# A change to a kernel

A Trainium2 kernel in raw Bass. Each change is traced through the code before it is run; then its result is given, and at the end why.

## The inputs

From the reference program:

~~~python
kernel_name = 'mk_gps_d4_gnn_r32_3acf6d'
~~~

The reference program's inputs, by name, type and shape:

~~~text
x: float32 [3125, 256]
src: int32 [50000]
dst: int32 [50000]
edge_weight: float32 [50000]
node_vec: float32 [3125]
L0_gnn_weight: float32 [256, 256]
L0_gnn_bias: float32 [256]
L0_mix_Wq: float32 [256, 256]
L0_mix_bq: float32 [256]
L0_mix_Wk: float32 [256, 256]
L0_mix_bk: float32 [256]
L0_mix_Wv: float32 [256, 256]
L0_mix_bv: float32 [256]
L0_mix_Wo: float32 [256, 256]
L0_mix_bo: float32 [256]
L0_mix_W1: float32 [256, 1024]
L0_mix_b1: float32 [1024]
L0_mix_W2: float32 [1024, 256]
L0_mix_b2: float32 [256]
L0_mix_ln1_g: float32 [256]
L0_mix_ln1_b: float32 [256]
L0_mix_ln2_g: float32 [256]
L0_mix_ln2_b: float32 [256]
L0_ffn_Wr: float32 [256, 8]
L0_ffn_br: float32 [8]
L0_ffn_W1: float32 [8, 256, 256]
L0_ffn_b1: float32 [8, 256]
L0_ffn_g1: float32 [8, 256]
L0_ffn_be1: float32 [8, 256]
L0_ffn_m1: float32 [8, 256]
L0_ffn_v1: float32 [8, 256]
L0_ffn_W2: float32 [8, 256, 256]
L0_ffn_b2: float32 [8, 256]
L0_ffn_g2: float32 [8, 256]
L0_ffn_be2: float32 [8, 256]
L0_ffn_m2: float32 [8, 256]
L0_ffn_v2: float32 [8, 256]
L0_ffn_Wo: float32 [8, 256, 256]
L0_ffn_bo: float32 [8, 256]
L1_gnn_W1: float32 [512, 256]
L1_gnn_a_src1: float32 [1, 4, 128]
L1_gnn_a_dst1: float32 [1, 4, 128]
L1_gnn_b1: float32 [512]
L1_gnn_W2: float32 [256, 512]
L1_gnn_a_src2: float32 [1, 1, 256]
L1_gnn_a_dst2: float32 [1, 1, 256]
L1_gnn_b2: float32 [256]
L1_mix_kln_weight: float32 [8, 1, 32]
L1_mix_kln_bias: float32 [8, 1, 32]
L1_mix_vln_weight: float32 [8, 1, 32]
L1_mix_vln_bias: float32 [8, 1, 32]
L1_ffn_Wr: float32 [256, 8]
L1_ffn_W1s: float32 [256, 1024]
L1_ffn_b1s: float32 [1024]
L1_ffn_W2s: float32 [1024, 256]
L1_ffn_b2s: float32 [256]
L1_ffn_W1p: float32 [8, 256, 1024]
L1_ffn_b1p: float32 [8, 1024]
L1_ffn_W2p: float32 [8, 1024, 256]
L1_ffn_b2p: float32 [8, 256]
L2_gnn_W1: float32 [256, 256]
L2_gnn_a_src1: float32 [4, 64]
L2_gnn_a_dst1: float32 [4, 64]
L2_gnn_b1: float32 [256]
L2_gnn_W2: float32 [256, 256]
L2_gnn_a_src2: float32 [1, 256]
L2_gnn_a_dst2: float32 [1, 256]
L2_gnn_b2: float32 [256]
L2_mix_t: float32 [4]
L2_mix_w_qkv: float32 [256, 384]
L2_mix_mem_kv: float32 [2, 4, 32, 4]
L2_mix_w_out: float32 [128, 256]
L2_mix_b_out: float32 [256]
L2_mix_g_out: float32 [256]
L2_mix_g_pre: float32 [256]
L2_ffn_attention_mask: float32 [8, 1, 1, 128]
L2_ffn_wr: float32 [256, 1]
L2_ffn_br: float32 [1]
L2_ffn_w1: float32 [256, 1024]
L2_ffn_b1: float32 [1024]
L2_ffn_w2: float32 [1024, 256]
L2_ffn_b2: float32 [256]
L3_gnn_gat_w: float32 [256, 256]
L3_gnn_gat_a_src: float32 [4, 64]
L3_gnn_gat_a_tgt: float32 [4, 64]
L3_gnn_gat_b: float32 [256]
L3_gnn_ln_local_g: float32 [256]
L3_gnn_ln_local_b: float32 [256]
L3_gnn_ln_global_g: float32 [256]
L3_gnn_ln_global_b: float32 [256]
L3_gnn_ln2_g: float32 [256]
L3_gnn_ln2_b: float32 [256]
L3_gnn_in_proj_w: float32 [512, 256]
L3_gnn_conv_w: float32 [256, 4]
L3_gnn_conv_b: float32 [256]
L3_gnn_x_proj_w: float32 [48, 256]
L3_gnn_dt_proj_w: float32 [256, 16]
L3_gnn_dt_proj_b: float32 [256]
L3_gnn_A_log: float32 [256, 16]
L3_gnn_D_param: float32 [256]
L3_gnn_out_proj_w: float32 [256, 256]
L3_gnn_wl: float32 [256, 256]
L3_gnn_wg: float32 [256, 256]
L3_gnn_ff1_w: float32 [512, 256]
L3_gnn_ff1_b: float32 [512]
L3_gnn_ff2_w: float32 [256, 512]
L3_gnn_ff2_b: float32 [256]
L3_mix_Wq: float32 [256, 256]
L3_mix_Wk: float32 [256, 256]
L3_mix_Wv: float32 [256, 256]
L3_mix_Wm: float32 [256, 256]
L3_mix_W1: float32 [512, 512]
L3_mix_W2: float32 [512, 256]
L3_mix_g1: float32 [256]
L3_mix_b1: float32 [256]
L3_mix_g2: float32 [256]
L3_mix_b2: float32 [256]
L3_ffn_gate_w: float32 [256, 8]
L3_ffn_gate_b: float32 [8]
L3_ffn_w1: float32 [8, 256, 1024]
L3_ffn_b1: float32 [8, 1024]
L3_ffn_w2: float32 [8, 1024, 256]
L3_ffn_b2: float32 [8, 256]
~~~

## The kernel

This version passes the check below. Parts that the changes do not touch are left out, as marked.

~~~python
from contextlib import ExitStack
import concourse.bass as bass
from concourse import mybir
from concourse.alu_op_type import AluOpType as ALU
F32 = mybir.dt.float32
BF16 = mybir.dt.bfloat16
I32 = mybir.dt.int32
ACT = mybir.ActivationFunctionType
AX = mybir.AxisListType
ts = bass.ts
N = 3125
E = 50000
# ... lines 13 to 20 left out
FE = -(-E // 128)
F = -(-FE // 4) * 4
# ... lines 23 to 26 left out
ET = NG * EB
# ... lines 28 to 49 left out
    def sem(self, name):
        s = self.nc.alloc_semaphore(f"{name}_{self.n}")
        self.sems.append(s)
        return s
# ... lines 54 to 61 left out
    def __init__(self, eng, sem, base=0):
        self.eng, self.sem, self.base, self.n = eng, sem, base, 0
# ... lines 64 to 300 left out
def rows_to_cols(nc, G, rows, M, dst, add=False):
    mo = M // 128
    with Stage(nc) as s:
        turned, out_done = [s.sem(x) for x in ("turned", "out")]
        with nc.Block() as block:
            @block.tensor
            def _(pe):
                pe.sem_inc(turned, U)
                for i in range(T // U):
                    for u in range(U):
                        pe.wait_ge(out_done, i * U + u + 1)
                        for m in range(mo):
                            mm = pe.transpose(G.PS[:, u, m * P:(m + 1) * P], rows[:, i * U + u, ts(m, 128)], G.ident[0:P, 0:P])
# ... lines 314 to 329 left out
def elu_to_cols(nc, G, rows, M, dst):
    mo = M // 128
    with Stage(nc) as s:
# ... lines 333 to 335 left out
        with nc.Block() as block:
            @block.tensor
            def _(pe):
                for t in range(T):
# ... lines 340 to 342 left out
                    for m in range(mo):
                        mm = pe.transpose(PS[:, t % 6, m * P:(m + 1) * P], rows[:, t, ts(m, 128)], G.ident[0:P, 0:P])
# ... lines 345 to 530 left out
def finish(nc, G, src, out):
    with Stage(nc) as s:
        rows = s.sb("rows", [P, T, D])
        by_row = src[:, :, 0:N].rearrange("p m (q t) -> p m q t", t=T)
        stored, turned, out_done = [s.sem(x) for x in ("stored", "turned", "out")]
        def store(eng, j):
            for i in range(j, T // U, 2):
                eng.wait_ge(out_done, (i + 1) * U)
                eng.dma_start(out.rearrange("(p t) d -> p t d", t=T)[:, i * U:(i + 1) * U, :],
                              rows[:, i * U:(i + 1) * U, :]).then_inc(stored, 16)
        with nc.Block() as block:
# ... lines 542 to 558 left out
            def _(v):
                for t in range(T):
                    v.wait_ge(turned, t + 1)
                    v.tensor_copy(rows[:, t, :], G.PS[0:P, t % 6, 0:D]).then_inc(out_done, 1)
def cols_to_rows(nc, G, src, rows, kb=KD):
    with Stage(nc) as s:
        turned, out_done = [s.sem(x) for x in ("turned", "out")]
        with nc.Block() as block:
# ... lines 567 to 576 left out
            def _(v):
                v.sem_inc(out_done, U)
                for i in range(T // U):
                    for u in range(U):
                        t = i * U + u
                        v.wait_ge(turned, U + t + 1)
                        v.tensor_copy(rows[:, ts(t, 1), :].rearrange("p a m -> p (a m)"),
# ... lines 584 to 692 left out
class Spread(Idle):
    def __init__(self, G, s, put, top, far):
        self.G, self.put, self.top, self.far = G, put, top, far
        self.rows = s.sb("token_rows", [P, T, D])
# ... lines 697 to 705 left out
    def vector_first(self, v):
        for t in range(T):
            v.wait_ge(self.turned, t + 1)
            v.tensor_copy(self.rows[:, t, :], self.G.PS[0:P, 6 + t % 2, 0:D]).then_inc(self.copied, 1)
    def gpsimd(self, pool):
        for t in range(T):
            pool.wait_ge(self.copied, t + 1)
            for a in range(self.top):
                pool.indirect_dma_start(self.far[:, :], bass.IndirectOffsetOnAxis(ap=self.put[:, t, a:a + 1], axis=0),
                                        self.rows[:, t, :], None).then_inc(self.moved, 16)
# ... lines 716 to 752 left out
def experts_ffn(nc, G, w1, b1, w2, b2, F, func, n, S, NT, tile_expert):
    MH, RB = F // 128, S // 128
    with Stage(nc) as s:
# ... lines 756 to 764 left out
        rows = lambda of, t: of[ts(t, S), :].rearrange("(a p) d -> p a d", p=128)
        expert = lambda eng, t: t if tile_expert is None else eng.value_load(tile_expert[0:1, ts(t, 1)], min_val=0, max_val=n - 1)
        with nc.Block() as block:
            @block.sync
            def _(sp):
                sp.sem_inc(freed, 2)
                for i in range(NT // 2):
                    for j in range(2):
# ... lines 773 to 775 left out
                        sp.dma_start(X[j][:, :, :], rows(G.slots, t)).then_inc(loaded[j], 16)
# ... lines 777 to 846 left out
            def _(pool):
                for i in range(NT // 2):
                    for j in range(2):
                        t = i * 2 + j
                        pool.wait_ge(y_done, 2 + (t + 1) * RB)
                        pool.dma_start(rows(G.results, t), Y[j][:, :, :]).then_inc(stored[j], 16)
# ... lines 853 to 867 left out
def routed_ffn(nc, G, I, wr, br, experts, n, top, func, S, shared=None):
# ... lines 869 to 893 left out
def bn_ffn(nc, G, I, out, n_exp=8):
# ... lines 895 to 981 left out
                    c(v.tensor_tensor(SH[:, l, :], SH[:, l, :], a("be"), ALU.add))
# ... lines 983 to 1120 left out
def outer_sums(nc, G, Kr, Vr, dst, ksum=None, kb=KD, extra=None, scale=1.0):
    with Stage(nc) as s:
        Z = s.sb("Z", [P, 128])
        S = s.sb("S", [128, kb])
# ... lines 1125 to 1209 left out
def key_value_sums(nc, G, wk, wv, bk, bv, kv, ksum):
    V0, RS = D, 4
    with Stage(nc) as s:
# ... lines 1213 to 1216 left out
        S = s.sb("S", [128, KD])
# ... lines 1218 to 1410 left out
                    pe.matmul(G.PS[:, 1, 0:HID], G.ones[:, :], tr[:, :], start=True, stop=True).then_inc(turned, 1)
                @block.scalar
                def _(act):
                    act.wait_ge(ready, 3)
                    act.activation(R[:, :, 0:HID], R[:, :, 0:HID], ACT.Exp).then_inc(exp_done, 1)
                    act.activation(K, K, ACT.Exp).then_inc(exp_done, 1)
                    act.activation(mem[:, 0, :], mem[:, 0, :], ACT.Exp).then_inc(exp_done, 1)
            outer_sums(nc, G, R[:, :, HID:2 * HID], R[:, :, 2 * HID:3 * HID], ctxm, sums, kb=1,
                       extra=(mem[:, 0, :], mem[:, 1, :]))
            def divide(c, v):
                c(v.tensor_reduce(part[:, :], sums[:, 0, :], AX.X, ALU.max))
                c(v.reciprocal(part[:, :], part[:, :]))
                c(v.tensor_scalar(ctxm[:, 0, :], ctxm[:, 0, :], part[:, 0:1], None, ALU.mult))
                c(v.memset(q[:, :, N:NC], 0.0))
            vec_steps(nc, divide)
            rows_to_cols(nc, G, R[:, :, 0:HID], HID, q)
        attend_cols(nc, G, q, ctxm, None, q, kb=1)
        y = xr
        dense_cols(nc, G, q, 1, p("w_out"), KD, y, bias=G.vec("L2_mix_b_out"))
        rms_cols(nc, G, y, G.xT, G.vec("L2_mix_g_out"), add=G.xT)
        add_cols(nc, flat3(G.xT), flat3(G.xn))
def mix3(nc, G, I):
    p = lambda n: I["L3_mix_" + n]
    with Stage(nc) as s:
        q = s.sb("q", [128, KD, NC])
        linear_attention(nc, G, p("Wq"), p("Wk"), p("Wv"), None, None, None, q)
        cat = s.sb("cat", [128, 4, NC])
        msg = cat[:, 2:4, :]
        dense_cols(nc, G, q, KD, p("Wm"), KD, msg)
        norm_cols(nc, G, msg, msg, gain=G.vec("L3_mix_g1"), shift=G.vec("L3_mix_b1"))
        copy_cols(nc, cat[:, 0:2, :], G.xn[:, :, :])
        ffn(nc, G, cat, 4, p("W1"), G.zero, p("W2"), G.zero, 512, ACT.Relu, q, base=False)
        norm_cols(nc, G, q, G.xT, gain=G.vec("L3_mix_g2"), shift=G.vec("L3_mix_b2"), add=G.xT)
        add_cols(nc, flat3(G.xT), flat3(G.xn))
class ScoreWeights:
    def __init__(self, G, I, s):
        p = lambda n: I[n]
        flat3a, flat2a = lambda n: p(n).rearrange("a h c -> (a h c)"), lambda n: p(n).rearrange("h c -> (h c)")
        self.G = G
        self.layers = [(p("L1_gnn_W1"), 2, 512, 4, flat3a("L1_gnn_a_src1"), flat3a("L1_gnn_a_dst1")),
                       (p("L1_gnn_W2"), 4, D, 1, flat3a("L1_gnn_a_src2"), flat3a("L1_gnn_a_dst2")),
                       (p("L2_gnn_W1_T"), 2, D, 4, flat2a("L2_gnn_a_src1"), flat2a("L2_gnn_a_dst1")),
                       (p("L2_gnn_W2_T"), 2, D, 1, flat2a("L2_gnn_a_src2"), flat2a("L2_gnn_a_dst2")),
                       (p("L3_gnn_gat_w"), 2, D, 4, flat2a("L3_gnn_gat_a_src"), flat2a("L3_gnn_gat_a_tgt"))]
        self.A = [s.sb(f"A{i}", [128, W // 128, 2 * H]) for i, (_, _, W, H, _, _) in enumerate(self.layers)]
        self.Wt = [s.sb(f"Wt{i}", [128, W // 128, kc * 128]) for i, (_, kc, W, _, _, _) in enumerate(self.layers)]
        self.O = [s.sb(f"O{i}", [128, kc, 2 * H]) for i, (_, kc, _, H, _, _) in enumerate(self.layers)]
        self.zeroed, self.mm_done, self.copied, self.stored = [s.sem("score_" + x) for x in ("zeroed", "mm", "copied", "stored")]
        self.loaded = [s.sem(f"score_loaded{i}") for i in range(len(self.layers))]
    def gpsimd(self, pool):
        for a in self.A:
            pool.memset(a[:, :, :], 0.0).then_inc(self.zeroed, 1)
    def load(self, act):
        for i, (wt, _, W, H, a_src, a_dst) in enumerate(self.layers):
            act.dma_start(self.Wt[i][:, :, :], wt.rearrange("(c p) k -> p c k", p=128)).then_inc(self.loaded[i], 16)
            act.wait_ge(self.zeroed, i + 1)
            m = min(W // H, 128)
            for j, a in enumerate((a_src, a_dst)):
                for r in range(0, W, m):
                    h, p0 = r // (W // H), r % 128
                    act.dma_start(self.A[i][p0:p0 + m, r // 128, j * H + h:j * H + h + 1],
                                  a[r:r + m].rearrange("(p a) -> p a", a=1)).then_inc(self.loaded[i], 16)
    def tensor(self, pe):
        for i, (_, kc, W, H, _, _) in enumerate(self.layers):
            pe.wait_ge(self.loaded[i], 16 * (1 + 2 * (W // min(W // H, 128))))
            for k in range(kc):
                for c in range(W // 128):
                    mm = pe.matmul(self.G.PS[:, 3, i * 32 + k * 2 * H:i * 32 + (k + 1) * 2 * H], self.Wt[i][:, c, ts(k, 128)], self.A[i][:, c, :],
                                   start=(c == 0), stop=(c == W // 128 - 1))
            mm.then_inc(self.mm_done, 1)
    def vector(self, v):
        for i, (_, kc, _, H, _, _) in enumerate(self.layers):
            v.wait_ge(self.mm_done, len(self.layers))
            v.tensor_copy(self.O[i][:, :, :], self.G.PS[:, 3, i * 32:i * 32 + kc * 2 * H].rearrange("p (k h) -> p k h", k=kc)).then_inc(self.copied, 1)
    def sync(self, sp):
        for i, (_, kc, _, H, _, _) in enumerate(self.layers):
            sp.wait_ge(self.copied, i + 1)
            sp.dma_start(self.G.wa[i].rearrange("(k p) h -> p k h", p=128), self.O[i][:, :, :]).then_inc(self.stored, 16)
        sp.wait_ge(self.stored, 16 * len(self.layers))
class Scatter(Idle):
    def __init__(self, G, s, later):
        self.G, self.now = G, FE - later
# ... lines 1493 to 1498 stand in the diff
        for f in range(self.now, FE):
            self.send(pool, f)
    def sync(self, sp):
        sp.wait_ge(self.scattered, 16 * FE)
        sp.dma_start(self.G.edges[:, :, :], self.G.sorted[0:ET * 128, :].rearrange("(p j) w -> p j w", p=128)).then_inc(self.fetched, 16)
        sp.wait_ge(self.fetched, 16)
def sort_edges(nc, G, I, scatter):
    MAGIC = 12582912.0
    NBATCH, NQ, GB = F // FB, F // 4, FB // 4
    with Stage(nc) as s:
        raw, val = s.sb("raw", [128, 2, 4, 128], I32), s.sb("val", [128, 2, 4, 128])
        col, hi, lo = [s.sb(x, [128, 2, F]) for x in ("col", "hi", "lo")]
        rows, fill = scatter.rows, s.sb("fill", [128, ET, 4], I32)
        oh = [s.sb(f"oh{j}", [128, FB, P], BF16) for j in range(2)]
        oh_hi, src_hi = s.sb("oh_hi", [128, F, T], BF16), [s.sb(f"src_hi{j}", [128, FB, T], BF16) for j in range(2)]
        dst_lo, src_lo = [s.sb(x, [128, 2, 4, P], BF16) for x in ("dst_lo", "src_lo")]
        ohT = [s.sb(f"ohT{j}", [P, 4, 128]) for j in range(2)]
        cnt = s.sb("cnt", [P, 3, 5, T])
        tot, ends, base_b = [s.sb(x, [128, T]) for x in ("tot", "ends", "base_b")]
        tot_i = s.sb("tot_i", [128, T], I32)
        batch_i, batch_no, bucket_f = s.sb("batch_i", [1, NG], I32), s.sb("batch_no", [1, NG]), s.sb("bucket_f", [1, NG])
        ranks, base, place = [s.sb(x, [128, F]) for x in ("ranks", "base", "place")]
        place_i, tile_i = scatter.place, s.sb("tile_i", [128, FB], I32)
        low_f, tile_f = s.sb("low_f", [128, FB]), s.sb("tile_f", [128, FB])
        near, lo_b = [s.sb(f"near{j}", [128, 512]) for j in range(4)], s.sb("lo_b", [128, 2, F], BF16)
        near_got, row_stored = [s.sem(f"near{j}") for j in range(4)], s.sem("row_stored")
        junk, junk2 = s.sb("junk", [128, 4, 128]), s.sb("junk2", [128, 4, T])
        late = s.sb("late", [128, 2])
        spare_i, spare, bad, none = s.sb("spare_i", [P, T], I32), s.sb("spare", [P, T]), s.sb("bad", [P, T]), s.sb("none", [P, T])
        start0 = s.sb("start0", [P, T])
        low_i = s.sb("low_i", [P, T], I32)
        made, loaded, filled, turned, steps, hot, tallied, deg, summed = [s.sem(x) for x in (
            "made", "loaded", "filled", "turned", "steps", "hot", "tallied", "deg", "summed")]
        hotT_mm, hotT_out, cnt_made, ranked, looked, based, dst_hot, src_hot, counted, src_done, placed = [s.sem(x) for x in (
            "hotT_mm", "hotT_out", "cnt_made", "ranked", "looked", "based", "dst_hot", "src_hot", "counted", "src_done",
            "placed")]
        src_hi_made, place_steps = s.sem("src_hi_made"), s.sem("place_steps")
        chosen = s.sem("chosen")
        vectors, cleared, nothing_made = [s.sem(x) for x in ("vectors", "cleared", "nothing")]
        nothing = s.sb("nothing", [128, 4 * D])
        scores = ScoreWeights(G, I, s)
        PS = G.PS
        with nc.Block() as block:
            @block.sync
            def _(sp):
                sp.wait_ge(made, 1)
                for j, name in enumerate(("src", "dst")):
                    whole = 128 * 128 * 3
                    sp.dma_start(raw[:, j, 0:3, :], I[name][0:whole].rearrange("(g r p) -> r g p", r=128, p=128)).then_inc(loaded, 16)
                    sp.dma_start(raw[0:6, j, 3, :], I[name][whole:whole + 768].rearrange("(r p) -> r p", p=128)).then_inc(loaded, 16)
                    sp.dma_start(raw[6:7, j, 3, 0:E - whole - 768],
                                 I[name][whole + 768:E].rearrange("(r p) -> r p", r=1)).then_inc(loaded, 16)
                sp.wait_ge(steps, 1)
                whole = 128 * 128 * 3
                sp.dma_start(G.dst_row[0:whole].rearrange("(g r p) -> r g p", r=128, p=128), val[:, 1, 0:3, :]).then_inc(row_stored, 16)
                sp.dma_start(G.dst_row[whole:F * 128].rearrange("(r p) -> r p", p=128), val[0:F - 384, 1, 3, :]).then_inc(row_stored, 16)
                sp.dma_start(G.noise[:, :], I["node_vec"].rearrange("(t p) -> p t", p=P)).then_inc(vectors, 16)
                for i, name in enumerate(VECTORS):
                    sp.dma_start(G.vectors[:, i, :], blocks(I[name])).then_inc(vectors, 16)
                for name in SMALL:
                    flat = I[name] if len(I[name].shape) == 1 else I[name].rearrange("e f -> (e f)")
                    sp.dma_start(G.small(name), blocks(flat)).then_inc(vectors, 16)
                sp.wait_ge(made, 3)
                sp.dma_start(G.sorted[0:ET * 128, :].rearrange("(p j) w -> p j w", p=128), fill[:, :, :]).then_inc(filled, 16)
                sp.wait_ge(row_stored, 32)
                sp.wait_ge(nothing_made, 1)
                for r in range(0, 24 * 384, 512):
                    sp.dma_start(G.slots[r:r + 512, :].rearrange("(p a) d -> p (a d)", p=128), nothing[:, :]).then_inc(cleared, 16)
                sp.dma_start(G.gate[0:8, N:NC], G.zero[0:8, 0:NC - N]).then_inc(cleared, 16)
                n_fills = 0
                for h in (1, 4):
                    w = (ET + T) * h
                    for a in range(0, w, CW):
                        b = min(a + CW, w)
                        sp.dma_start(G.fills[h].rearrange("(p j) h -> p (j h)", p=128)[:, a:b], G.zero[:, 0:b - a]).then_inc(cleared, 16)
                        n_fills += 1
                for q in range(NQ):
                    if q >= 4:
                        sp.wait_ge(ranked, q - 3)
                    sp.dma_start(near[q % 4][:, :], over(G.dst_row[512 * q:512 * q + 512], 128)).then_inc(near_got[q % 4], 16)
                sp.wait_ge(vectors, 16 * (len(VECTORS) + len(SMALL) + 1))
                scores.sync(sp)
                sp.wait_ge(cleared, 16 * (19 + n_fills))
            @block.gpsimd
            def _(pool):
                pool.memset(raw[:, :, :, :], N).then_inc(made, 1)
                scores.gpsimd(pool)
# ... lines 1586 to 1657 left out
            def _(v):
# ... lines 1659 to 1671 left out
                for k in range(NBATCH):
# ... lines 1673 to 1676 left out
                    if k == 0:
                        c(v.memset(rows[:, :, :], 0))
                        c(v.tensor_copy(rows[:, :, 0], col[:, 0, :]))
                        c(v.tensor_copy(rows[:, :, 1:2].bitcast(F32).rearrange("p f a -> p (f a)"), col[:, 1, :]))
                        c(v.tensor_copy(rows[:, :, 2:3].bitcast(F32).rearrange("p f a -> p (f a)"), lo[:, 1, :]))
# ... lines 1682 to 1875 left out
def edge_weights(nc, G, AL, H, TW, loops, everywhere, sums, spare=None):
# ... lines 1877 to 1879 left out
    with Stage(nc) as s:
# ... lines 1881 to 1896 left out
        split, hot, gathered, taken, summed, steps, dmoved, dgot, dload, zturned, tail, ready, rows_done, exp_done, back, out = [
            s.sem(x) for x in ("split", "hot", "gathered", "taken", "summed", "steps", "dmoved", "dgot", "dload", "zturned", "tail",
                               "ready", "rows", "exp", "back", "out")]
# ... lines 1900 to 1905 left out
        with nc.Block() as block:
# ... lines 1907 to 1922 left out
            def _(sp):
                def rows(k):
# ... lines 1925 to 1934 left out
                rows(0)
                rows(1)
                for k in range(NQ // 2):
                    if k + 2 < NQ // 2:
                        rows(k + 2)
# ... lines 1940 to 2042 left out
                    c(v.tensor_tensor(z, PS[0:TT, 4 + g, 0:H * 128].rearrange("p (h q) -> p h q", h=H), L[:, g, :, :], ALU.add))
                    c(v.scalar_tensor_tensor(out=z, in0=z, scalar=0.2, in1=z, op0=ALU.mult, op1=ALU.max))
                    if everywhere:
                        c(v.tensor_tensor(z, z, G.pad[:, g, :].unsqueeze(1).to_broadcast([TT, H, 128]), ALU.add))
                        return
                    for h in range(H):
                        ins = v.tensor_tensor_scan(L[:, g, h, :], G.edge_of[:, g, 0:128], Z[:, g, h, :], NEG, ALU.add, ALU.max)
                    c(ins)
                    for h in range(H):
                        ins = v.tensor_tensor_scan(B[:, g, h, ::-1], G.edge_of[:, g, 1:129][:, ::-1], L[:, g, h, ::-1], NEG, ALU.add, ALU.max)
                    c(ins)
                for n in range(NQ + 1):
                    if n < NQ and (H == 1 or n % 2 == 0):
                        if n >= 3:
                            v.wait_ge(gathered, n - 2)
                        v.wait_ge(got[(n // 2) % RR], 16 * (n // 2 // RR + 1))
                        v.tensor_scalar(hotT[n % 3][:, :], rowb[(n // 2) % RR][:, 512 * (n % 2):512 * (n % 2) + 512], G.pidx[0:P, :], None,
                                        ALU.is_equal).then_inc(hot, 1)
                    if n >= 2:
                        total(n - 2)
                    if n >= 1:
                        take(n - 1)
                    for g in chunk_at.get(n, []) if n < NQ else []:
                        chunk(g)
                total(NQ - 1)
                for g in chunk_at.get(NQ, []):
                    chunk(g)
                if everywhere:
                    c(v.tensor_reduce(one[:, :], flat(Z), AX.X, ALU.max))
                    v.sem_inc(ready, 1)
                    v.wait_ge(rows_done, 1)
                    c(v.tensor_reduce(top[:, :], PS[0:1, 0, 0:TT], AX.X, ALU.max))
                    v.sem_inc(ready, 1)
                    v.wait_ge(rows_done, 2)
                    c(v.tensor_copy(wide[:, :], PS[0:TT, 1, 0:1]))
                    v.tensor_scalar(flat(Z), flat(Z), wide[:, :], None, ALU.subtract).then_inc(tail, 1)
                    return
                v.sem_inc(ready, 1)
                c(v.memset(rowI[:, :, :], NEG))
                v.wait_ge(rows_done, 1)
                c(v.tensor_tensor_scan(rowF[:, 0, :], G.gates[0:H, 0, :], PS[0:H, 0, 0:ET], NEG, ALU.add, ALU.max))
                c(v.tensor_tensor_scan(rowF[:, 1, ::-1], G.gates[0:H, 1, ::-1], PS[0:H, 1, 0:ET][:, ::-1], NEG, ALU.add, ALU.max))
                c(v.tensor_tensor(rowI[:, 0, 1:ET], rowF[:, 0, 0:ET - 1], G.cont[0:H, 1:ET], ALU.add))
                c(v.tensor_tensor(rowI[:, 1, 0:ET - 1], rowF[:, 1, 1:ET], G.cont[0:H, 1:ET], ALU.add))
                v.sem_inc(ready, 1)
                v.wait_ge(rows_done, 2)
                c(v.tensor_copy(sc[:, :, :, :], PS[0:TT, 2, 0:2 * CT * H].rearrange("p (a c h) -> p a c h", a=2, c=CT)))
                for j, mask in enumerate((G.in_first, G.in_last)):
                    for g in range(CT):
                        for h in range(H):
                            ins = v.scalar_tensor_tensor(out=B[:, g, h, :], in0=mask[:, g, :], scalar=sc[:, j, g, h:h + 1],
                                                         in1=B[:, g, h, :], op0=ALU.add, op1=ALU.max)
                    c(ins)
                if loops:
                    c(v.tensor_tensor(flat(Z), flat(Z), flat(B), ALU.subtract))
                    for g in range(CT):
                        ins = v.tensor_tensor(B[:, g, :, :], B[:, g, :, :], G.ends_run[:, g, :].unsqueeze(1).to_broadcast([TT, H, 128]),
                                              ALU.mult)
                    ins.then_inc(tail, 1)
                else:
                    v.tensor_tensor(flat(Z), flat(Z), flat(B), ALU.subtract).then_inc(tail, 1)
class EdgeSums:
    def __init__(self, G, s, table, W, H, TW, acc, slots, room=None, bank=0, banks=None, split=None, clock=True):
        self.G, self.table, self.W, self.H, self.TW, self.acc, self.slots = G, table, W, H, TW, acc, slots
        self.HT = TW.shape[2] if H else 0
        self.WH = W + self.HT
        self.wide = self.WH > 512
        self.bank, self.clock = bank, clock and not self.wide
        self.banks = banks or (3 if self.wide else 5)
        self.C = W // H if H else W
        self.split = split or (0 if H <= 1 else H // 2)
        if room is None:
            self.R = s.sb("R", [128, slots, self.WH])
        else:
            self.R = room[:, 0:slots * self.WH].rearrange("p (u w) -> p u w", u=slots)
        self.hot = [s.sb(f"hot{j}", [128, TB, P]) for j in range(HB)]
        self.got = [s.sem(f"got{j}") for j in range(slots)]
        self.summed, self.put, self.hot_done, self.tails, self.low, self.high = [s.sem("edge_" + x) for x in (
            "summed", "put", "hot", "tails", "low", "high")]
    def gather(self, pool, g):
# ... lines 2123 to 2128 stand in the diff
        eng.wait_ge(self.got[g % self.slots], 16 * (g // self.slots + 1))
    def scalar(self, act, g):
        if not self.H:
            return
        u, C = g % self.slots, self.C
        self.landed(act, g)
        for h in range(self.split, self.H):
            ins = act.activation(self.R[:, u, h * C:(h + 1) * C], self.R[:, u, h * C:(h + 1) * C], ACT.Copy, scale=self.TW[:, g, h:h + 1])
        ins.then_inc(self.high, 1)
    def one_hots(self, v, b):
        if b >= HB:
            v.wait_ge(self.summed, (b - HB + 1) * TB)
        v.tensor_tensor(self.hot[b % HB][:, :, :], self.G.iota[:, :].unsqueeze(1).to_broadcast([128, TB, P]),
                        self.G.edges[:, b * TB:(b + 1) * TB, 2:3].bitcast(F32).to_broadcast([128, TB, P]),
                        ALU.is_equal).then_inc(self.hot_done, 1)
    def scale(self, v, b):
        if not self.H:
            return
        g, n = b * TB, self.split
        u = g % self.slots
        if g >= self.slots:
            v.wait_ge(self.summed, g + TB - self.slots)
        v.tensor_copy(self.R[:, u:u + TB, self.W:self.WH], self.TW[:, g:g + TB, :]).then_inc(self.tails, 1)
        if n:
            for j in range(TB):
                self.landed(v, g + j)
            r = self.R[:, u:u + TB, 0:n * self.C].rearrange("p t (h c) -> p t h c", h=n)
            v.tensor_tensor(r, r, self.TW[:, g:g + TB, 0:n].unsqueeze(3).to_broadcast([128, TB, n, self.C]), ALU.mult).then_inc(self.low, 1)
    def targets(self, nc, b):
        _, blocks_of = nc.values_load_multi_w_load_instructions(
            self.G.bucket[0:1, ts(b, TB)], engines=[mybir.EngineType.DVE], min_val=0, max_val=T - 1,
            skip_runtime_bounds_check_because="a count of at most T - 1 comparisons that hold")
        return blocks_of
    def add(self, v, g, b):
        k = g % self.banks
        v.wait_ge(self.summed, g + 1)
        if g:
            v.wait_ge(self.put, g)
        to = self.acc[:, ts(b, 1), 0:self.WH].rearrange("p a w -> p (a w)")
        if self.wide:
            to = to.rearrange("p (a w) -> p a w", a=2)
            v.tensor_tensor(to, to, self.G.PS[0:P, 2 * k:2 * k + 2, 0:self.WH // 2], ALU.add).then_inc(self.put, 1)
        else:
            v.tensor_tensor(to, to, self.G.PS[0:P, self.bank + k, 0:self.WH], ALU.add).then_inc(self.put, 1)
    def tensor(self, pe, g):
        u, k, half, b = g % self.slots, g % self.banks, self.WH // 2, g // TB
        hot = self.hot[b % HB][:, g % TB, :]
        pe.wait_ge(self.hot_done, b + 1)
        if self.H:
            pe.wait_ge(self.tails, b + 1)
            pe.wait_ge(self.high, g + 1)
        if self.split:
            pe.wait_ge(self.low, b + 1)
        if not self.H:
            self.landed(pe, g)
        if g >= self.banks:
            pe.wait_ge(self.put, g - self.banks + 1)
        if self.wide:
            for a in range(2):
                mm = pe.matmul(self.G.PS[0:P, 2 * k + a, 0:half], hot, self.R[:, u, a * half:(a + 1) * half], start=True, stop=True)
        else:
            mm = pe.matmul(self.G.PS[0:P, self.bank + k, 0:self.WH], hot, self.R[:, u, :], start=True, stop=True)
        mm.then_inc(self.summed, 1)
        if self.clock:
            keep_clock(pe, self.G)
def keep_clock(pe, G):
    pe.matmul(G.PS[:, 6, 0:4 * P], G.ident_b[:, :], G.iota_b[:, :].unsqueeze(1).to_broadcast([128, 4, P]), start=True, stop=True)
def aggregate(nc, G, sums, early=0, own=None, ranking=None):
    NB = ET // TB
    with Stage(nc) as s:
        own_here = s.sem("own")
        with nc.Block() as block:
            @block.sync
            def _(sp):
                if ranking:
                    ranking.sync(sp)
                if own is not None:
                    sp.dma_start(own[:, :, :], sums.table.rearrange("(t p) d -> p t d", p=P)).then_inc(own_here, 16)
                    sp.wait_ge(own_here, 16)
            @block.gpsimd
# ... lines 2209 to 2415 left out
        to = dst[:, :, 0:N].rearrange("p m (q t) -> p m q t", t=T)
# ... lines 2417 to 2466 left out
def gather_to_cols(nc, G, far, index, dst):
    with Stage(nc) as s:
        rows = s.sb("rows", [P, T, D])
        got = [s.sem(f"got{i}") for i in range(T // U)]
        turned, out_done = s.sem("turned"), s.sem("out")
        with nc.Block() as block:
            @block.gpsimd
            def _(pool):
                for t in range(T):
                    pool.indirect_dma_start(rows[:, t, :], None, far[:, :],
                                            bass.IndirectOffsetOnAxis(ap=index[:, t:t + 1], axis=0)).then_inc(got[t // U], 16)
            @block.tensor
            def _(pe):
                for t in range(T):
# ... lines 2481 to 2484 left out
                    for m in range(KD):
                        mm = pe.transpose(G.PS[:, t % 6, m * P:(m + 1) * P], rows[:, t, ts(m, 128)], G.ident[0:P, 0:P])
# ... lines 2487 to 2766 left out
def gnn3(nc, G, I):
    p = lambda n: I["L3_gnn_" + n]
    S, R = 16, 16
# ... lines 2770 to 2852 left out
        G.blockmask, G.before, G.upto = sb("blockmask", [128, 128]), sb("before", [P, P]), sb("upto", [P, P])
        G.after = sb("after", [128, 128])
# ... lines 2855 to 2934 left out
~~~

## The check

Each version is built for the chip and then run in the instruction-level simulator with its race detector on. The run must end, and the outputs must be finite and agree with the reference within bounds. A version can fail by a data race, a semaphore race, a deadlock, NaN or inf, wrong values, a read of memory that it has not written, or a refusal by the build. The simulator fills memory that was never written with NaN and refuses most reads of bytes that still belong to an earlier tile.

## Change 1, to the kernel above

~~~diff
--- before.py
+++ after.py
@@ -1493,6 +1493,8 @@
         self.rows, self.place = s.sb("edge_rows", [128, F, 4], I32), s.sb("edge_place", [128, F], I32)
         self.scattered, self.fetched = s.sem("scattered"), s.sem("fetched")
     def send(self, pool, f):
+        if f >= 2:
+            pool.wait_ge(self.scattered, 16 * (f - 1))
         pool.indirect_dma_start(self.G.sorted[:, :], bass.IndirectOffsetOnAxis(ap=self.place[:, f:f + 1], axis=0),
                                 self.rows[:, f, :], None).then_inc(self.scattered, 16)
     def gpsimd(self, pool):
@@ -2123,6 +2125,8 @@
         u = g % self.slots
         if g >= self.slots:
             pool.wait_ge(self.summed, g - self.slots + 1)
+        if g >= 2:
+            self.landed(pool, g - 2)
         pool.indirect_dma_start(self.R[:, u, 0:self.W], None, self.table[:, :],
                                 bass.IndirectOffsetOnAxis(ap=self.G.edges[:, g, 0:1], axis=0)).then_inc(self.got[u], 16)
     def landed(self, eng, g):
~~~

### Trace

1. Hunk one alters `Scatter.send`: for `f >= 2` the pool queue first runs `pool.wait_ge(self.scattered, 16 * (f - 1))`. It touches semaphore `scattered` and no buffer. Hunk two alters `EdgeSums.gather`: for `g >= 2` the pool queue first runs `self.landed(pool, g - 2)`. It touches the semaphores `got[...]`. No shape, bank, operand or space changes.

2. Hunk one, the count. With E = 50000, `FE = -(-E // 128)` is 391 and F is 392. Each send carries `.then_inc(self.scattered, 16)`. Before send f, sends 0 to f-1 have been issued, so 16f increments are coming or done. The new wait asks for 16(f-1), one DMA short of the total. At f = 2 it asks for 16 of 32; at f = 200, 3184 of 3200; at f = 390, 6224 of 6240.

3. Can the wait hang? Every trip asks for less than what has already been issued, and the indirect DMAs need nothing further from the pool queue. The split at `self.now = FE - later` does not alter this if sends run in order: `range(self.now, FE)` continues with the same semaphore and the same f. Reachability closes, so no deadlock comes from here.

4. Which increments meet it? At f = 2, sends 0 and 1 can both be in flight, since neither waits on `scattered`. The value 16 can come from send 0 whole, from send 1 whole, or from a mixture of engine increments. The Trainium skill's DMA page says that a transfer's engines post their +1s independently, that two in-flight DMAs sharing one semaphore can satisfy a count before the earlier has landed, and that one semaphore per in-flight slot is needed. The same holds later: before send 3 the wait asks 32 of 48, and passing f = 2 at 16 did not establish that send 0 was complete.

5. Does something else order the sends? Both go out on the pool queue, but the skill's DMA page says that placing DMAs on the same queue does not order their completion. Between sends the printed code adds no full-count wait. The sort's call site and any wait on `placed` around it are left out. The printed tail loop, `for f in range(self.now, FE): self.send(pool, f)`, has nothing between trips. There, consecutive sends overlap whatever the earlier part did, as long as `later` is at least two; that value is not shown.

6. Does the ambiguity harm data? `self.rows` and `self.place` are not rewritten in `send`, and the sole printed reader of the scattered result is guarded by `sp.wait_ge(self.scattered, 16 * FE)`, 6256, the full total. Values therefore stay right. The defect is in the wait itself: different increments can meet it, which the check lists as a failure of its own.

7. Comparison with the other printed DMA counts. `row_stored` is waited at 32 after two transfers, the whole. `cleared` is waited at 16·(19 + n_fills): 24·384/512 = 18 fills, plus one gate, plus the fills, the whole. The rings `near_got[q % 4]` and `got[g % self.slots]` use a semaphore per slot. The new `scattered` wait is the odd one: a partial count on a shared semaphore with a later DMA already in flight.

8. Hunk two. `landed` reads `eng.wait_ge(self.got[g % self.slots], 16 * (g // self.slots + 1))`. For example with 8 slots, g = 2 waits `got[0]` at 16; g = 9 waits `got[7]` at 16; g = 10 waits `got[0]` at 32. Could another DMA feed that semaphore? The next user of slot (g-2) is gather g-2+slots, which is not yet issued at g when slots is at least 2. The previous user, g-2-slots, finished before g-2 was issued: `pool.wait_ge(self.summed, g - self.slots + 1)` implies its matmul ran, and that matmul follows a landed wait, directly or through `high`. Exactly one DMA can meet each wait.

9. Could hunk two hang? Gather g-2 was issued earlier on the same queue and needs no later pool instruction. The wait is always reachable, and it only limits gathers in flight to about two.

10. Weighing: hunk two is sound. Hunk one puts a partial-count wait on a semaphore fed by two concurrent DMAs, beginning at send 2 if the sort issues it freely and otherwise in the tail loop. Data and progress survive, so the forecast is a semaphore race, reported at `scattered`. The remaining doubt is whether the detector regards one queue's increments as ordered.

Verdict before the run: it fails with a semaphore race (chance of passing: 19 in 100).

### Result

The version failed with a semaphore race.

~~~text
SemaphoreRace: Pool (I-610) waits for semaphore $100 scattered_3 >= 16, which can be met by Pool (I-604) (incremented it to 16) and also by Pool (I-607) (incremented it to 32): on hardware the wait may pass after either.
~~~

## Trying a fix

Step 4 found it: I-604 and I-607 are sends 0 and 1, raising `scattered_3` to 16 and 32, and I-610 is the wait before send 2. A repair must count every send issued; draining each pair keeps two in flight on the same semaphore.

~~~diff
--- before.py
+++ after.py
@@ -1494,6 +1494,6 @@
         self.scattered, self.fetched = s.sem("scattered"), s.sem("fetched")
     def send(self, pool, f):
-        if f >= 2:
-            pool.wait_ge(self.scattered, 16 * (f - 1))
+        if f >= 2 and f % 2 == 0:
+            pool.wait_ge(self.scattered, 16 * f)
         pool.indirect_dma_start(self.G.sorted[:, :], bass.IndirectOffsetOnAxis(ap=self.place[:, f:f + 1], axis=0),
                                 self.rows[:, f, :], None).then_inc(self.scattered, 16)
~~~

Before an even send f, exactly f sends have been issued, so 16 * f needs all of their increments, and every later send is ordered after the wait. No count is out of reach, and the total of 16 * FE stays. What remains is that sends likely run in order in the left-out lines, and that the per-slot waits in `gather` have not been reached by a run yet. Chance of passing: 88 in 100.

The patched version passed the check.

The run confirms that the patched version passes with both hunks together, though not on a chip; hunk two was not proven alone. The race is cured with more order than needed: an even send can no longer overlap the one before it. "A repair must count every send issued" is false: one semaphore per slot, as with `got`, would also do. That early sends run in order is a guess at left-out lines.

## Why change 1 failed

Among DMA increments not yet waited for, as here, one that a wait does not count is safe only when ordered after the wait or after the counted increments, a rule of the checker. Send 1's increment is ordered after neither the wait for 16 nor send 0's increment. Before the change no printed wait split the count: in the printed lines `sp` alone waited, for the full `16 * FE`.

On a chip the wait might pass early, but it guards no data: `rows` and `place` are not rewritten in the printed sends. No chip run was made.

The trace in hindsight. The forecast was right, and step 4 decided it. Its remark that one semaphore per in-flight slot is needed is too narrow for a repair: the patched version keeps one semaphore and waits for all that has been issued on it.

Step 7 holds: among the DMA waits it names, only the new `scattered` wait is a partial count on a shared semaphore with a later DMA already in flight.

Step 5 left the sort's call site open as left out; the message settles that the wait at 16 is already ambiguous. Step 10's doubt about one queue's increments is settled too: the detector did not take those of sends 0 and 1 as ordered. Step 8's finding on `got` was not contradicted: the patched version passed with `gather` as the change left it.

To carry over. When a throttling wait is added to a stream of DMAs that share one semaphore, check whether its count is the total already issued on that semaphore; if a later DMA already issued is not ordered after the counted increments, order it so, wait for the whole total or give each in-flight slot its own semaphore.
